# A change to a kernel

A Trainium2 kernel in raw Bass. Each change is traced through the code before it is run; then its result is given, and at the end why.

## The inputs

From the reference program:

~~~python
kernel_name = 'mk_decoder_postln_d1_seqx_r2_14f615'
~~~

The reference program's inputs, by name, type and shape:

~~~text
x: float32 [16, 512, 512]
ctx_1024: float32 [16, 512, 512]
L0_attn_Wqkv: float32 [1536, 512]
L0_attn_bqkv: float32 [1536]
L0_attn_Wproj: float32 [512, 512]
L0_attn_bproj: float32 [512]
L0_attn_scale: float32 []
L0_xattn_wqg: float32 [512]
L0_xattn_bqg: float32 [512]
L0_xattn_wkg: float32 [512]
L0_xattn_bkg: float32 [512]
L0_xattn_wvg: float32 [512]
L0_xattn_bvg: float32 [512]
L0_xattn_wql: float32 [512]
L0_xattn_bql: float32 [512]
L0_xattn_wkl: float32 [512]
L0_xattn_bkl: float32 [512]
L0_xattn_wvl: float32 [512]
L0_xattn_bvl: float32 [512]
L0_xattn_wp: float32 [512]
L0_xattn_bp: float32 [512]
L0_ffn_Wr: float32 [512, 8]
L0_ffn_br: float32 [8]
L0_ffn_W1: float32 [8, 512, 2048]
L0_ffn_b1: float32 [8, 2048]
L0_ffn_W2: float32 [8, 2048, 512]
L0_ffn_b2: float32 [8, 512]
~~~

## The kernel

This version passes the check below. Parts that the changes do not touch are left out, as marked.

~~~python
import numpy as np
import concourse.bass as bass
from concourse import mybir
from contextlib import ExitStack
F32 = mybir.dt.float32
F32R = mybir.dt.float32r
U32 = mybir.dt.uint32
ALU = mybir.AluOpType
ACT = mybir.ActivationFunctionType
AX = mybir.AxisListType
P = 128
NB = 16
T = 512
C = 512
CC = C // P
TT = T // P
HD = 32
NH = C // HD
XH = 4
# ... lines 20 to 22 left out
SEG = P // TT
SUM = 32
EPS_DEN = 0.001
EPS_LN = 1e-05
XSCALE = float(C) ** -0.5
HALVES = 2 * FC
JOBS = 3 * CC
NQ = 3
NR = 2
NW = 4
NX = 3
# ... lines 34 to 39 stand in the diff
    due = min(batch * per + n, NB * per)
    return due if due > 0 else None
def inside(b):
    return 0 <= b < NB
def rank(b):
    return min(b, BY_DMA.start)
def routed(b):
    return min(b, LOGITS_BY_DMA.start)
def plan(usual, *first):
    return np.array(list(first) + [usual] * (NB - len(first)))
def at(i, h, slot):
    return next((b for b in range(max(i - 3, 0), min(i + 2, NB)) if slot[b] == HALVES * (i - b) + h), None)
# ... lines 52 to 57 left out
JOB = [plan(*p) for p in ((0, 0, -12, -13), (1, 1, -10, -11), (2, 3, -5, -11), (4, 5, -3, -9), (5, 7, -1, -8), (6, 8, 0, -6), (10, 11, 2, 6), (11, 12, 2, 7), (12, 13, 4, 8), (14, 15, 5, 9), (15, 16, 8, 12), (16, 17, 9, 13))]
# ... lines 59 to 66 left out
HIGH = plan(22, 20, 21, 23)
LOW = plan(23, 21, 23, 25)
PROJECT = plan(25, 23, 25, 26)
# ... lines 70 to 72 left out
GRAM = plan(33)
SCORES = plan(34, 33)
CTX_ROW = plan(35, 33, 36)
KEEP_CSUM = plan(28)
LOAD_CSUM = plan(31)
X_SUM = plan(36, 34, 37)
EXPS = plan(39, 36, 40)
WEIGH = plan(40, 37, 43)
TURN = plan(43, 41, 46)
KEEP_CONST = plan(42)
LOAD_CONST = plan(45)
ADD_CONST = plan(47)
CONST = plan(44, 43, 47)
ATTEND = plan(45, 43, 48)
NORM_2 = plan(51, 51, 53)
MEAN = plan(54, 53, 57)
GATHER = plan(55)
ROUTE = plan(56, 54, 59)
CHOOSE = plan(57, 57, 58)
# ... lines 92 to 97 stand in the diff
        def sb(name, shape, dt=F32):
            return ctx.enter_context(nc.sbuf_tensor(name, shape, dt))
# ... lines 100 to 106 stand in the diff
        diag = sb("diag", [P, 2, XH, P], F32R)
        xT_raw = sb("xT_raw", [P, CC, T])
# ... lines 109 to 114 left out
        X = [sb(f"x{n}", [P, TT, C]) for n in range(NX)]
        ctx_tok = sb("ctx_tok", [P, TT, C])
        y = ctx_tok
        ctx_T = sb("ctx_T", [P, CC, T])
        e_f, r_f = sb("e_f", [P, T]), sb("r_f", [P, T])
        k_sum, kv_sum, q = sb("k_sum", [P, T]), sb("kv_sum", [P, T]), sb("q", [P, T])
        rows = sb("rows", [P, 8, C])
# ... lines 122 to 125 left out
        const_b = sb("const_b", [P, C])
        x_sum = sb("x_sum", [P, C])
# ... lines 128 to 142 left out
        neg_max, neg_scaled, e_sum, e_rec, e_rec2, k_const = (
            sb(n, [P, 2, XH]) for n in ("neg_max", "neg_scaled", "e_sum", "e_rec", "e_rec2", "k_const"))
# ... lines 145 to 150 stand in the diff
        stats, mv = sb("stats", [P, 3, TT, 6]), sb("mv", [P, 3, TT, 2])
        var_e, rstd, neg_m, shift = (sb(n, [P, 3, TT]) for n in ("var_e", "rstd", "neg_m", "shift"))
        M0, M1, M2, H_PS = (ctx.enter_context(nc.psum_tensor(n, [P, 512], F32)) for n in ("m0", "m1", "m2", "h_ps"))
        acc = [ctx.enter_context(nc.psum_tensor(f"acc{t}", [P, C], F32)) for t in range(TT)]
        AB = [M0, M1]
        den_ps = M0[:, 0:P]
        by_head = M2[:, :].rearrange("p (h e) -> p h e", h=XH)
        col_ps = M2[:, 0:XH * SUM].rearrange("p (h e) -> p h e", h=XH)
# ... lines 159 to 165 stand in the diff
        wq_in = [sem(f"wq_in{s}") for s in range(NQ)]
        xT_in, xT1_in, xtok_in, ctx_in, ctxT_in = sem("xT_in"), sem("xT1_in"), sem("xtok_in"), sem("ctx_in"), sem("ctxT_in")
        xT0_in = [sem(f"xT0_in{t}") for t in range(CC)]
        xhi_done, xlo_done = sem("xhi_done"), sem("xlo_done")
        k_mm, v_mm, q_mm = sem("k_mm"), sem("v_mm"), sem("q_mm")
        ek_done, eq_done = sem("ek_done"), sem("eq_done")
        k_done, kv_done, kc_done = sem("k_done"), sem("kv_done"), sem("kc_done")
        kvc_done, q_done, qk_done, num_done = sem("kvc_done"), sem("q_done"), sem("qk_done"), sem("num_done")
# ... lines 174 to 179 stand in the diff
        rstd_done = [sem(f"rstd{n}_done") for n in range(3)]
        nm_done = [sem(f"nm{n}_done") for n in range(3)]
# ... lines 182 to 185 left out
        g_mm, sx_mm, c_mm, cb_done = sem("g_mm"), sem("sx_mm"), sem("c_mm"), sem("cb_done")
# ... lines 187 to 191 left out
        aT_mm, kb_mm, aT_done, kb_done, x1c_done = (sem(n) for n in ("aT_mm", "kb_mm", "aT_done", "kb_done", "x1c_done"))
        out_mm, res2_done = sem("out_mm"), sem("res2_done")
        xsum_done, x2sum_done = sem("xsum_done"), sem("x2sum_done")
        mean_mm, part_done, route_mm, logit_done, top_done, found_done, idx_done = (
            sem(n) for n in ("mean_mm", "part_done", "route_mm", "logit_done", "top_done", "found_done", "idx_done"))
# ... lines 197 to 201 left out
        up_mm, h_done, hhi_done, hlo_done, down_mm, acc_mm = (
            sem(n) for n in ("up_mm", "h_done", "hhi_done", "hlo_done", "down_mm", "acc_mm"))
# ... lines 204 to 209 stand in the diff
            return (acc if a == 1 or a == 2 and j < EARLY else AB)[j % 2]
        def out_bank(c, t):
            return (acc[2], acc[3], H_PS, M2)[t] if c == 0 else M2
        def tr_bank(b, j):
            return (M2, acc[2], acc[3], M0)[j] if b == 0 else (M2, M0, M1, M2)[j]
# ... lines 215 to 218 left out
        def numer(a):
            return X[NX - 1] if a == 1 else y
        def qk(a):
            return raw[:, :, :].rearrange("p r (s n) -> p (r s) n", s=2) if a == 1 else xT_raw
        def y_hi(a):
            return x2T_hi if a == 1 else xT_hi
        def y_lo(a):
# ... lines 226 to 228 left out
        def staged(j):
            return (raw_q, X[1], ctx_T)[j // 4][:, j % 4, :]
        def held(j):
            if j < NQ:
                return wq[:, j, :, :, :].rearrange("p s t n -> p (s t n)")
            if j < NQ + 2 * NW:
                return (we_hi, we_lo)[(j - NQ) // NW][:, (j - NQ) % NW, :]
            return h_hi[:, :, :].rearrange("p t n -> p (t n)")
        def up_bank(b, f):
            if b == 0 and f == 1:
                return acc[3]
            return (H_PS, M0, M1, M2)[f - LAST] if b == NB - 1 and f >= LAST else H_PS
        def h_part(usual, last, b, f):
            return last[:, f - LAST, :] if b == NB - 1 and f >= LAST else usual[:, f % 2, :]
        block = ctx.enter_context(nc.Block())
        MADE = 11
        head_ps = H_PS[:, :].rearrange("p (t c) -> p t c", t=CC)
        zeros = s_a[:, 1, :, :].rearrange("p h e -> p (h e)")
# ... lines 247 to 253 stand in the diff
                sp.dma_start(wq_dram[j], held(j).bitcast(F32)).then_inc(wq_st[j % NQ], 16)
            def load_job(a, j):
                if (due := upto(a, CC, j // 3) if j >= NQ else upto(a - 1, CC, CC)) is not None:
                    sp.wait_ge(JOB_MM[j % NQ], due)
# ... lines 258 to 263 stand in the diff
                    load_raw(0)
            load_raw(1)
# ... lines 266 to 269 left out
            for j in range(3, JOBS):
# ... lines 271 to 273 left out
            sp.dma_start(X[NX - 1][:, :, :].rearrange("p t n -> p (t n)"), d["w_proj"]).then_inc(wp_in, 16)
            sp.dma_start(X[0][:, :, :], d["x_tok"][0]).then_inc(xtok_in, 16)
            sp.dma_start(rows[:, :, :], d["rows"].broadcast_to([P, 8, C])).then_inc(consts_in, 16)
            sp.dma_start(wr[:, :], d["wr"]).then_inc(consts_in, 16)
            sp.dma_start(br[:, :], d["br"]).then_inc(consts_in, 16)
            for i in range(NB + 3):
                for h in range(HALVES):
                    for j, slot in enumerate(JOB):
                        if (a := at(i, h, slot)) is not None:
                            if a == 0:
# ... lines 284 to 290 stand in the diff
                            sp.wait_ge(norm_done, TT * z + TT)
                            sp.dma_start(out[z], X[z % NX][:, :, :]).then_inc(stored, 16)
                        else:
# ... lines 294 to 299 stand in the diff
                        if a == 1:
                            sp.wait_ge(wqlo_done, JOBS)
                        if a == NX - 1:
                            sp.wait_ge(g_mm, 2)
                        sp.dma_start(X[a % NX][:, :, :], d["x_tok"][a]).then_inc(xtok_in, 16)
                    if (a := at(i, h, LOAD_XT)) is not None and a > 0 and inside(a + 1):
# ... lines 306 to 313 stand in the diff
                            sp.wait_ge(out_mm, due)
                        if (due := upto(a - 1, XH, XH)) is not None:
                            sp.wait_ge(csum_done, due)
                        if a == 0:
                            sp.wait_ge(wqlo_done, JOBS)
# ... lines 319 to 334 left out
        def _(pool):
# ... lines 336 to 359 left out
            def rstd_of_tile(t):
                z, one = NB - 1, slice(t, t + 1)
# ... lines 362 to 381 left out
            def mix(i, h):
# ... lines 383 to 405 left out
                for t in range(TT):
                    if (c := at(i, h, ADD_CONST + t)) is not None and c in BY_DMA:
                        pool.wait_ge(const_in, 16 * (c - BY_DMA.start + 1))
                        pool.wait_ge(res2_done, TT * c + t + 1)
                        pool.tensor_tensor(X[c % NX][:, t, :], X[c % NX][:, t, :], const_b[:, :], ALU.add).then_inc(x1c_done, 1)
                if (c := at(i, h, CONST + 1)) is not None and c > 0 and c not in BY_DMA:
# ... lines 412 to 414 left out
                    for t in range(TT):
                        pool.tensor_tensor(X[c % NX][:, t, :], X[c % NX][:, t, :], const_b[:, :], ALU.add).then_inc(x1c_done, 1)
                if (a := at(i, h, LOAD_X + 1)) is not None:
                    pool.wait_ge(xtok_in, 16 * a + 16)
                    pool.dma_start(X[a % NX][:, :, :], d["b_proj"].broadcast_to([P, TT, C]), accum_op=ALU.add).then_inc(xb_done, 16)
# ... lines 420 to 425 left out
                if (a := at(i, h, CTX_SUM + 1)) is not None and a not in BY_DMA:
# ... lines 427 to 429 left out
                    if a > 1:
# ... lines 431 to 437 stand in the diff
                for h in range(HALVES):
                    mix(i, h)
# ... lines 440 to 451 stand in the diff
                    act.wait_ge(k_done, CC * a + cc + 1)
                ps = bank(a, 3 * cc + 2 * n)
                act.activation(e_f[:, :], ps[:, :], ACT.Exp, bias=sb_qkv[:, col:col + 1], scale=scale[:, 0:1]).then_inc(done, 1)
                act.activation(r_f[:, :], ps[:, :], ACT.Relu, bias=sb_qkv[:, col:col + 1], scale=scale[:, 0:1]).then_inc(done, 1)
            def split_x(a):
                act.wait_ge(xT_in, 16 * a - 16)
                if (due := upto(a - 1 if a > 2 else 0, TT, TT)) is not None:
                    act.wait_ge(proj_mm, due)
                for n in range(2):
                    act.activation(xT_hi[:, 2 * n:2 * n + 2, :], xT_raw[:, 2 * n:2 * n + 2, :], ACT.Copy).then_inc(xhi_done, 1)
            def normalise(n, b):
                x = X[b % NX]
# ... lines 464 to 469 left out
                                   scale=rstd[:, n, t:t + 1]).then_inc((x1_done, x2_done, norm_done)[n], 1)
# ... lines 471 to 476 stand in the diff
                    act.wait_ge(av_done, due)
# ... lines 478 to 480 left out
            def split_x2(b, j):
                act.wait_ge(tr_mm, CC * b + j + 1)
                if b == 0:
                    act.wait_ge(proj_mm, 2 * TT)
                if (due := upto(b - 1, FC, FC)) is not None:
                    act.wait_ge(up_mm, due)
                act.activation(x2T_hi[:, j, :], tr_bank(b, j)[:, :], ACT.Copy).then_inc(x2hi_done, 1)
            def split_w(g):
# ... lines 489 to 491 left out
                elif g == 0:
                    act.wait_ge(q_mm, 2 * CC)
                    for n in range(NQ):
                        act.wait_ge(wq_st[n], 16 * CC)
                act.activation(we_hi[:, g % NW, :], raw[:, g % NR, :], ACT.Copy).then_inc(whi_done, 1)
# ... lines 497 to 510 left out
            def mix(i, h):
# ... lines 512 to 557 left out
                if (e := at(i, h, GATHER)) is not None and e in LOGITS_BY_DMA:
                    act.wait_ge(part_done, e + 1)
# ... lines 560 to 564 left out
                if at(i, h, JOB[8]) == 0:
                    act.wait_ge(made, MADE)
                    act.activation(ones_r[:, :], ones[:, :], ACT.Copy).then_inc(masks_done, 1)
                    act.wait_ge(heads_mm, 1)
                    act.activation(head_all[:, :, :], head_ps, ACT.Copy).then_inc(masks_done, 1)
                    act.activation(rden_all[:, :], zeros, ACT.Copy).then_inc(masks_done, 1)
                    act.wait_ge(masks_done, 3)
                if at(i, h, DEN) == 0:
                    act.wait_ge(wp_in, 16)
                    act.activation(wp_hi[:, :, :].rearrange("p t n -> p (t n)"),
                                   X[NX - 1][:, :, :].rearrange("p t n -> p (t n)"), ACT.Copy).then_inc(wphi_done, 1)
                if (c := at(i, h, NORM_2)) is not None:
                    normalise(1, c)
                if (a := at(i, h, RALL)) is not None:
                    act.wait_ge(rden_done, 3 * a + 3)
                    if (due := upto(a - 1, CC, CC)) is not None:
                        act.wait_ge(rb_mm, due)
                    for s in range(TT):
# ... lines 583 to 591 stand in the diff
                        act.wait_ge(diag_done, a)
                    elif a > BY_DMA.start:
                        act.wait_ge(csum_st, 16 * (a - BY_DMA.start))
                    if (due := upto(a - 2, TT, TT)) is not None:
                        act.wait_ge(x1c_done, due)
                    for hd in range(XH):
                        if (due := upto(a, XH, hd)) is not None:
                            act.wait_ge(csum_done, due)
                        act.activation(const_b[:, :], ctx_T[:, hd, :], ACT.Copy,
                                       accum_out=c_col[:, hd:hd + 1]).then_inc(csum_done, 1)
                if at(i, h, SPLIT_1) == 0:
                    act.wait_ge(xT1_in, 32)
                    act.activation(x2T_hi[:, 0:2, :], hid[:, :, :], ACT.Copy).then_inc(xhi_done, 1)
                    act.activation(x2T_hi[:, 2:4, :], x1_rest, ACT.Copy).then_inc(xhi_done, 1)
                if (a := at(i, h, SPLIT_X)) is not None and a > 0 and inside(a + 1):
# ... lines 607 to 630 left out
        def _(dve):
# ... lines 632 to 668 left out
            def numerator(a, cc):
                dve.wait_ge(q_done, CC * a + cc + 1)
                dve.wait_ge(kvc_done, CC * a + cc + 1)
                if a == 1:
                    dve.wait_ge(wplo_done, 1)
                elif a > 1:
                    dve.wait_ge(g_mm, a if a > 2 else 1)
                dve.tensor_tensor(numer(a)[:, cc, :], q[:, :], kv_sum[:, :], ALU.mult).then_inc(num_done, 1)
            def denominator(a):
# ... lines 678 to 686 left out
                dve.scalar_tensor_tensor(rden[:, :], den[:, :].bitcast(F32), low_rows[:, 0:1], rden[:, :],
                                         ALU.mult, ALU.add).then_inc(rden_done, 1)
            def times_reciprocal(a, cc):
                dve.wait_ge(rb_mm, CC * a + cc + 1)
                dve.wait_ge(num_done, CC * a + cc + 1)
                dve.tensor_tensor(numer(a)[:, cc, :], numer(a)[:, cc, :], AB[(cc + 1) % 2][:, :], ALU.mult).then_inc(y_done, 1)
# ... lines 693 to 698 stand in the diff
                else:
                    dve.wait_ge((res1_done, res2_done, res3_done)[n], TT * b + t + 1)
                if (due := upto(b - 1, TT, TT)) is not None:
                    dve.wait_ge(mv_done[n], due)
                dve.bn_stats(stats[:, n, t, :], X[b % NX][:, t, :]).then_inc(st_done[n], 1)
            def moments(n, b, tiles=range(TT)):
                for t in tiles:
                    dve.wait_ge(st_done[n], TT * b + t + 1)
                    if t == 0:
                        if (due := upto(b - 1, 1, 1)) is not None:
                            dve.wait_ge(shift_done[n], due)
                    dve.bn_aggr(mv[:, n, t, :], stats[:, n, t, :]).then_inc(mv_done[n], 1)
                some = slice(tiles[0], tiles[-1] + 1)
                dve.wait_ge(mv_done[n], TT * b + some.stop)
                dve.tensor_scalar(var_e[:, n, some], mv[:, n, some, 1], EPS_LN, None, ALU.add).then_inc(ve_done[n], 1)
                dve.tensor_scalar(neg_m[:, n, some], mv[:, n, some, 0], -1.0, None, ALU.mult).then_inc(nm_done[n], 1)
            def normalise_rest(n):
                dve.wait_ge(shift_done[n], 1)
                for t in range(2, TT):
                    dve.tensor_scalar(X[0][:, t, :], X[0][:, t, :], rstd[:, n, t:t + 1], shift[:, n, t:t + 1],
                                      ALU.mult, ALU.add).then_inc((x1_done, x2_done)[n], 1)
            def residual1(a, t):
                dve.wait_ge(proj_mm, TT * a + t + 1)
# ... lines 722 to 857 left out
            def mix(i, h):
# ... lines 859 to 869 left out
                for j, slot in enumerate(JOB):
                    if (a := at(i, h, slot + 1)) is not None:
                        cc, part = divmod(j, 3)
# ... lines 873 to 898 left out
                for t in range(TT):
                    if (c := at(i, h, ATTEND + 1 + t)) is not None:
                        residual2(c, t)
                        if c not in BY_DMA:
                            statistics(1, c, t)
                            if t == TT - 1:
                                moments(1, c)
                for t in range(TT):
                    if (c := at(i, h, ADD_CONST + t)) is not None and c in BY_DMA:
                        statistics(1, c, t)
                        if t == TT - 1:
                            moments(1, c)
                if at(i, h, SPLIT_1 + 2) == 0:
                    dve.wait_ge(xhi_done, CC + 2)
                    dve.tensor_tensor(x2T_lo[:, 2:4, :], x1_rest, x2T_hi[:, 2:4, :].bitcast(F32), ALU.subtract).then_inc(xlo_done, 1)
                if (a := at(i, h, DEN + 1)) is not None:
                    denominator(a)
                if at(i, h, DEN + 1) == 0:
                    dve.wait_ge(wphi_done, 1)
                    dve.tensor_tensor(wp_lo[:, :, :], X[NX - 1][:, :, :], wp_hi[:, :, :].bitcast(F32), ALU.subtract).then_inc(wplo_done, 1)
                for n in range(2):
# ... lines 920 to 938 stand in the diff
                if at(i, h, NORM_1) == 0:
# ... lines 940 to 942 left out
                if (a := at(i, h, SPLIT_X + 1)) is not None and a > 0 and inside(a + 1):
# ... lines 944 to 947 left out
            for t in range(CC):
                dve.wait_ge(xhi_done, t + 1)
                dve.tensor_tensor(xT_lo[:, t, :], xT_raw[:, t, :], xT_hi[:, t, :].bitcast(F32), ALU.subtract).then_inc(xlo_done, 1)
# ... lines 951 to 960 left out
            dve.reduce_sum(low_rows[:, :], low_set[:, :], AX.X).then_inc(preset, 1)
# ... lines 962 to 980 left out
        def _(pe):
# ... lines 982 to 989 left out
            def qkv(a, cc, part):
# ... lines 991 to 1010 left out
                for t in range(CC):
# ... lines 1012 to 1016 left out
                    last = pe.matmul(bank(a, j)[:, :], w[:, 0, t, :], x_lo[:, t, :], start=False, stop=(t == CC - 1))
                last.then_inc(JOB_MM[part], 1)
            def denominator(a):
# ... lines 1020 to 1023 left out
                for cc in range(CC):
                    for s in range(TT):
                        last = pe.matmul(M0[s * SEG:s * SEG + SEG, 0:P], head_sum[:, cc, :], qk(a)[:, cc, s * P:s * P + P],
                                         start=(cc == 0), stop=(cc == CC - 1))
                last.then_inc(den_mm, 1)
            def spread_reciprocal(a, cc):
# ... lines 1030 to 1034 left out
                if cc >= 2:
                    pe.wait_ge(y_done, CC * a + cc - 1)
                pe.matmul(AB[(cc + 1) % 2][:, :], head_all[:, cc, :], rden_all[:, :], start=True, stop=True).then_inc(rb_mm, 1)
            def project(a, t):
                if t == 0 and a == 0:
                    pe.wait_ge(wplo_done, 1)
                if t < 2:
                    pe.wait_ge(y_done, CC * a + 3 + t)
                else:
                    pe.wait_ge(res1_done, TT * a + t - 1)
                ts = slice(t * P, t * P + P)
                ps = AB[(t + 1) % 2][:, :]
                for j in range(CC):
                    if t == 0:
                        pe.wait_ge(ylo_done, CC * a + j + 1)
                    pe.matmul(ps, y_hi(a)[:, j, ts], wp_hi[:, j, :], start=(j == 0), stop=False)
# ... lines 1051 to 1056 stand in the diff
                if (due := upto(c - 1, TT, TT)) is not None:
                    pe.wait_ge(res2_done, due)
                if (due := upto(c - 1, CC, CC)) is not None:
                    pe.wait_ge(x2lo_done, due)
                for h in range(XH):
                    hs = slice(h * P, h * P + P)
                    for t in range(TT):
                        last = pe.matmul(by_head[:, h, :], X[c % NX][:, t, hs], context(c)[:, t, hs], start=(t == 0), stop=(t == TT - 1))
                last.then_inc(g_mm, 1)
            def ctx_sums(c):
# ... lines 1067 to 1069 left out
                pe.matmul(row_bank(c), ones_r[:, :], diag[:, 0, :, :], start=True, stop=False)
                pe.matmul(row_bank(c), ones_r[:, :], diag[:, 1, :, :], start=False, stop=True).then_inc(c_mm, 1)
            def x_sums(c):
# ... lines 1073 to 1080 left out
                for h in range(XH):
                    for t in range(TT if c == 0 else 1):
                        for k in range(0, P, SEG):
                            ks = slice(h * P + k, h * P + k + SEG)
                            last = pe.matmul(col_ps[k:k + SEG, h, :], X[0][:, t, ks] if c == 0 else x_sum[:, ks], ones[:, 0:SUM],
                                             start=(t == 0), stop=(c > 0 or t == TT - 1))
                last.then_inc(sx_mm, 1)
            def means(e):
# ... lines 1089 to 1091 left out
                for t in range(TT if e == 0 else 1):
                    if e == 0:
                        pe.wait_ge(x2_done, t + 1)
                    for j in range(CC):
                        js = slice(j * P, j * P + P)
                        last = pe.matmul(mean_ps[j * SEG:j * SEG + SEG, :], ones[:, 0:SEG], X[0][:, t, js] if e == 0 else x_sum[:, js],
# ... lines 1098 to 1104 left out
            def attention_T(c):
                pe.wait_ge(asum_done, c + 1)
                pe.wait_ge(sx_done, c + 1)
                for h in range(XH):
                    last = pe.transpose(M2[:, h * P:h * P + P], a_v[:, 0, h, :], ident[:, :])
                last.then_inc(aT_mm, 1)
            def constant_rows(c, t):
                ps = out_bank(c, t)[:, :].rearrange("p (h e) -> p h e", h=XH)
# ... lines 1113 to 1118 left out
            def attend(c, t):
# ... lines 1120 to 1126 left out
                ps = out_bank(c, t)
                for h in range(XH):
                    last = pe.matmul(ps[:, h * P:h * P + P], ctx_T[:, h, t * P:t * P + P], aT[:, h, :], start=(c > 0 or h == 0),
                                     stop=(c > 0))
                if c == 0:
                    if t == 0:
                        pe.wait_ge(diag2_done, 1)
                    last = constant_rows(c, t)
                last.then_inc(out_mm, 1)
            def transpose_x2(b, j):
                if j == 0:
                    pe.wait_ge(x2_done, TT * b + TT)
                    if b in LOGITS_BY_DMA:
                        pe.wait_ge(part_done, b + 1)
                    else:
# ... lines 1142 to 1147 stand in the diff
                if b > 0 and j == 3:
                    pe.wait_ge(x2lo_done, CC * b + 1)
                for t in range(TT):
                    last = pe.transpose(tr_bank(b, j)[:, t * P:t * P + P], X[b % NX][:, t, j * P:j * P + P], ident[:, :])
                last.then_inc(tr_mm, 1)
            def up(b, f):
# ... lines 1154 to 1162 left out
                ps = up_bank(b, f)[:, :]
                for j in range(CC):
                    js = slice(j * P, j * P + P)
# ... lines 1166 to 1169 left out
                    last = pe.matmul(ps, we_lo[:, g % NW, js], x2T_hi[:, j, :], start=False, stop=(j == CC - 1))
                last.then_inc(up_mm, 1)
            def down(b, f):
# ... lines 1173 to 1175 left out
                for t in range(TT):
# ... lines 1177 to 1188 left out
                    for n, (hx, wx) in enumerate(((h_hi, we_hi), (h_hi, we_lo), (h_lo, we_hi))):
                        last = pe.matmul(acc[t][:, :], hx[:, f % 2, ts], wx[:, g % NW, C:], start=(f == 0 and n == 0),
# ... lines 1191 to 1194 left out
            def down_last():
                b = NB - 1
                early = [(t, f) for t in range(2) for f in range(LAST, FC - 1)] + [(t, FC - 1) for t in range(2)]
                for t, f in early + [(t, f) for t in range(2, TT) for f in range(LAST, FC)]:
# ... lines 1199 to 1203 left out
                    for n, (hx, wx) in enumerate(((xT_hi, we_hi), (xT_hi, we_lo), (xT_lo, we_hi))):
                        last = pe.matmul(acc[t][:, :], hx[:, f - LAST, ts], wx[:, g % NW, C:], start=False,
# ... lines 1206 to 1208 left out
            def mix(i, h):
# ... lines 1210 to 1246 left out
                    route(c)
                if (c := at(i, h, FFN - 1)) is not None:
# ... lines 1249 to 1256 stand in the diff
            for cc in range(CC):
                for s in range(TT):
                    last = pe.matmul(head_ps[s * SEG:s * SEG + SEG, cc, :], head_sum[:, cc, :], ident[:, :], start=True, stop=True)
            last.then_inc(heads_mm, 1)
            keep_busy(M2, 1)
# ... lines 1262 to 1271 left out
def kernel(**inputs):
# ... lines 1273 to 1286 left out
    wq, wk, wv = np.split(g["L0_attn_Wqkv"], 3, axis=0)
# ... lines 1288 to 1319 left out
~~~

## The check

Each version is built for the chip and then run in the instruction-level simulator with its race detector on. The run must end, and the outputs must be finite and agree with the reference within bounds. A version can fail by a data race, a semaphore race, a deadlock, NaN or inf, wrong values, a read of memory that it has not written, or a refusal by the build. The simulator fills memory that was never written with NaN and refuses most reads of bytes that still belong to an earlier tile. The race detector takes semaphore waits and drains, with what follows from them, as order. Queue order serves between TensorE's matmuls and transposes, except in the row-tile case below; on another engine it does not order a compute instruction's write after an earlier compute instruction's read, whatever the distance. It also counts as data races, when nothing orders them, two engines on one PSUM bank and 32-partition quadrant, reads included; two matmuls from different row tiles of one tiling mode into one bank and quadrant; and two Pool instructions in which different Q7 cores both read or both write the same 16 partitions, the cores being counted from each operand's start partition. A wait on an engine's compute instruction covers its earlier compute instructions. Most reads of SBUF or PSUM bytes last written under another tensor's name are refused, padding included.

## Change 1, to the kernel above

~~~diff
--- before.py
+++ after.py
@@ -34,6 +34,18 @@
 EARLY = 6
 AHEAD = 8
 LAST = FC - 4
+SEVEN = range(5, NB)
+RING = 4
+Q = C // 2
+A11, A12, A22, S1, S2, S3, S4 = range(7)
+LEFT = (A11, A12, A22, S2, S1, S3, S4)
+B11, B21, T4, T2, T1, T3, B22 = range(7)
+PRODUCTS = ((0, 1), (2,), (3, 4), (5, 6))
+RINGS = (14, 15, 16, 17)
+PREP = {"load": (3, 17), "combine T1": (3, 20), "load B22": (3, 21), "combine T2": (3, 24), "hi T1": (3, 26), "lo T1": (3, 27), "store T1": (3, 29),
+        "combine T4": (4, 17), "hi T2": (4, 18), "lo T2": (4, 19), "store T2": (4, 20),
+        "hi T4": (4, 22), "lo T4": (4, 23), "store T4": (4, 25),
+        "combine T3": (4, 28), "hi T3": (4, 29), "lo T3": (4, 30), "store T3": (4, 31), "store plain": (2, 20)}
 LOGITS_BY_DMA = range(2, NB - 1)
 BY_DMA = range(3, NB - 1)
 def upto(batch, per, n):
@@ -92,6 +104,7 @@
 FFN = plan(64, 62)
 def build(nc, d, out):
     wq_dram = nc.dram_tensor("wq_scratch", [JOBS, P, 2 * CC * P], F32, kind="Internal").ap()
+    wp_dram = nc.dram_tensor("wp_scratch", [7, P, 2, 2, Q], F32, kind="Internal").ap()
     csum_dram = nc.dram_tensor("csum_scratch", [NB, C], F32, kind="Internal").ap()
     const_dram = nc.dram_tensor("const_scratch", [NB, C], F32, kind="Internal").ap()
     with ExitStack() as ctx:
@@ -100,7 +113,8 @@
         def sem(name):
             return ctx.enter_context(nc.semaphore(name))
         wq = sb("wq", [P, NQ, 2, CC, P], F32R)
-        wp_hi, wp_lo = sb("wp_hi", [P, CC, C], F32R), sb("wp_lo", [P, CC, C], F32R)
+        wp = sb("wp", [P, 2, CC, C], F32R)
+        wp_hi, wp_lo = wp[:, 0, :, :], wp[:, 1, :, :]
         raw = sb("raw", [P, NR, 2 * C])
         we_hi, we_lo = sb("we_hi", [P, NW, 2 * C], F32R), sb("we_lo", [P, NW, 2 * C], F32R)
         raw_q = raw[:, :, :].rearrange("p r (s n) -> p (r s) n", s=2)
@@ -145,6 +159,7 @@
         k_all, k_all2 = sb("k_all", [P, XH]), sb("k_all2", [P, XH])
         by_expert, part_logits = sb("by_expert", [P, P]), sb("part_logits", [P, 1])
         logits, top, found = sb("logits", [1, NE]), sb("top", [1, NE]), sb("found", [1, NE], U32)
+        mixed = sb("mixed", [P, 2, C])
         logit_row, logit_sum = sb("logit_row", [1, P]), sb("logit_sum", [1, NE])
         idx = sb("idx", [1, NB], U32)
         b1 = sb("b1", [P, 2, FC])
@@ -159,7 +174,7 @@
         mean_ps, route_ps = M2[:, 0:P], M2[0:1, 0:NE]
         made, masks_done, preset, heads_mm = sem("made"), sem("masks_done"), sem("preset"), sem("heads_mm")
         small_in, consts_in = sem("small_in"), sem("consts_in")
-        rq_in = [sem(f"rq_in{j}") for j in range(JOBS)]
+        w_in = [sem(f"w_in{j}") for j in range(JOBS)]
         wp_in, wphi_done, wplo_done = sem("wp_in"), sem("wphi_done"), sem("wplo_done")
         wqhi_done, wqlo_done = sem("wqhi_done"), sem("wqlo_done")
         wq_st = [sem(f"wq_st{s}") for s in range(NQ)]
@@ -174,6 +189,8 @@
         den_mm, den_max, rden_done, rall_done, rb_mm = (sem(n) for n in ("den_mm", "den_max", "rden_done", "rall_done", "rb_mm"))
         y_done, yhi_done, ylo_done = sem("y_done"), sem("yhi_done"), sem("ylo_done")
         proj_mm, xb_done, res1_done = sem("proj_mm"), sem("xb_done"), sem("res1_done")
+        sum_done, seven_mm, add_done, p1_done, late_done = (sem(n) for n in ("sum_done", "seven_mm", "add_done", "p1_done", "late_done"))
+        t_done, wp_st = sem("t_done"), sem("wp_st")
         st_done = [sem(f"st{n}_done") for n in range(3)]
         mv_done = [sem(f"mv{n}_done") for n in range(3)]
         ve_done = [sem(f"ve{n}_done") for n in range(3)]
@@ -204,6 +221,31 @@
         b2_done, res3_done, stored = [sem("b2_done0"), sem("b2_done1")], sem("res3_done"), sem("stored")
         JOB_MM = (k_mm, v_mm, q_mm)
         x1_rest = a_v[:, :, :, :].rearrange("p v h e -> p v (h e)")
+        def before(a):
+            return a - SEVEN.start
+        def now(i, h, what):
+            return (i, h) == PREP[what]
+        def highs(a, n):
+            return CC * SEVEN.start + 7 * before(a) + n if a in SEVEN else CC * a + n
+        lows = highs
+        def quarter(x, k, n):
+            return x[:, 2 * k:2 * k + 2, Q * n:Q * n + Q]
+        def piece(a, b, low):
+            if b in (S1, S2, S3):
+                return wq[:, b - S1, low, :, :].rearrange("p t n -> p (t n)").rearrange("p (k n) -> p k n", k=2)
+            k, i = {A11: (0, 0), A12: (1, 0), A22: (1, 1), S4: (0, 1)}[b]
+            return quarter((y_lo if low else y_hi)(a), k, i)
+        def ring(r):
+            flat = wp[:, :, :, :].rearrange("p s t n -> p (s t n)")
+            return flat[:, 4 * Q * r:4 * Q * r + 4 * Q].rearrange("p (s k n) -> p s k n", s=2, k=2)
+        mix_a, mix_b = mixed[:, 0, :], mixed[:, 1, :]
+        diag_hi, diag_lo = (diag[:, n, :, :].rearrange("p h e -> p (h e)") for n in (1, 0))
+        def halves(x):
+            return x.rearrange("p (m n) -> p m n", m=2)
+        def raw_sum(b):
+            return halves({S1: k_sum, S2: kv_sum, S3: e_f, S4: q}[b][:, :])
+        def product_bank(o):
+            return (M0, M1, M2)[o % 3]
         def by_column(row):
             return row.rearrange("(h p) -> p h", h=XH)
         def bank(a, j):
@@ -247,7 +289,7 @@
         @block.sync
         def _(sp):
             def load_raw(j):
-                sp.dma_start(staged(j), d["w_qkv"][j]).then_inc(rq_in[j], 16)
+                sp.dma_start(staged(j), d["w_qkv"][j]).then_inc(w_in[j], 16)
             def store_job(j):
                 sp.wait_ge(wqhi_done, j + 1)
                 sp.wait_ge(wqlo_done, j + 1)
@@ -258,6 +300,54 @@
                 if a == 2:
                     sp.wait_ge(wq_st[j % NQ], 16 * CC)
                 sp.dma_start(wq[:, j % NQ, :, :, :].rearrange("p s t n -> p (s t n)").bitcast(F32), wq_dram[j]).then_inc(wq_in[j % NQ], 16)
+            def load_ring(a, o):
+                n = 7 * before(a) + o
+                if n < RING:
+                    sp.wait_ge(proj_mm, TT * SEVEN.start)
+                    sp.wait_ge(wp_st, 16 * 14)
+                else:
+                    k, p = divmod(n - RING, 7)
+                    if p < 6:
+                        sp.wait_ge(seven_mm, 6 * k + p + 1)
+                    else:
+                        sp.wait_ge(proj_mm, TT * (SEVEN.start + k + 1))
+                sp.dma_start(ring(n % RING).rearrange("p s k n -> p (s k n)").bitcast(F32),
+                             wp_dram[o].rearrange("p s k n -> p (s k n)")).then_inc(w_in[n % RING], 16)
+            def load_block(to, k, n):
+                src = d["w_proj"].rearrange("p (t n) -> p t n", t=CC)
+                sp.dma_start(to.rearrange("p (k n) -> p k n", k=2), quarter(src, k, n)).then_inc(wp_in, 16)
+            def store_block(o):
+                for p, part in enumerate((diag_hi, diag_lo)):
+                    sp.dma_start(wp_dram[o, :, p, :, :].rearrange("p k n -> p (k n)"), part.bitcast(F32)).then_inc(wp_st, 16)
+            def prepare(i, h):
+                if now(i, h, "store plain"):
+                    sp.wait_ge(wplo_done, 1)
+                    for o, (k, n) in ((B11, (0, 0)), (B21, (1, 0)), (B22, (1, 1))):
+                        for p, half_of in enumerate((wp_hi, wp_lo)):
+                            sp.dma_start(wp_dram[o, :, p, :, :], quarter(half_of, k, n).bitcast(F32)).then_inc(wp_st, 16)
+                if now(i, h, "load"):
+                    sp.wait_ge(kb_mm, 2)
+                    sp.wait_ge(c_mm, 3)
+                    load_block(mix_a, 0, 1)
+                    load_block(mix_b, 0, 0)
+                if now(i, h, "load B22"):
+                    sp.wait_ge(t_done, 1)
+                    load_block(mix_a, 1, 1)
+                if now(i, h, "store T1"):
+                    sp.wait_ge(wplo_done, 2)
+                    store_block(T1)
+                    load_block(mix_b, 1, 0)
+                if now(i, h, "store T2"):
+                    sp.wait_ge(wplo_done, 3)
+                    store_block(T2)
+                    load_block(mix_a, 1, 1)
+                if now(i, h, "store T4"):
+                    sp.wait_ge(wplo_done, 4)
+                    store_block(T4)
+                    load_block(mix_b, 0, 1)
+                if now(i, h, "store T3"):
+                    sp.wait_ge(wplo_done, 5)
+                    store_block(T3)
             for t in range(CC):
                 sp.dma_start(xT_raw[:, t, :], d["xT"][0, :, t, :]).then_inc(xT0_in[t], 16)
                 if t == 0:
@@ -284,7 +374,7 @@
                                 store_job(j)
                             if a > 1 and j + NQ < JOBS:
                                 load_job(a, j + NQ)
-                            if a > 0 and inside(a + 1) and j + NQ >= JOBS:
+                            if a > 0 and inside(a + 1) and j + NQ >= JOBS and a not in SEVEN:
                                 load_job(a + 1, j + NQ - JOBS)
                     if (z := at(i, h, FFN + 45)) is not None:
                         if z < NB - 1:
@@ -294,6 +384,19 @@
                             for t in range(TT):
                                 sp.wait_ge(norm_done, TT * z + t + 1)
                                 sp.dma_start(out[z, :, t, :], X[z % NX][:, t, :]).then_inc(stored, 16)
+                    prepare(i, h)
+                    for n, some in ((0, (4, 5)), (1, (6,))):
+                        if (a := at(i, h, PROJECT + n)) is not None and a in SEVEN:
+                            for o in some:
+                                load_ring(a, o)
+                    for n, some in ((2, (0, 1)), (3, (2,))):
+                        if (a := at(i, h, PROJECT + n)) is not None and a in SEVEN and inside(a + 1):
+                            sp.wait_ge(seven_mm, 6 * before(a) + 3 + n)
+                            for j in some:
+                                load_job(a + 1, j)
+                    for o in range(RING):
+                        if (a := at(i, h, plan(RINGS[o]))) is not None and a in SEVEN:
+                            load_ring(a, o)
                     if (a := at(i, h, LOAD_X)) is not None and a > 0:
                         if (due := upto(a - NX, 16, 16)) is not None:
                             sp.wait_ge(stored, due)
@@ -306,8 +409,13 @@
                         sp.wait_ge(den_mm, a + 1 if a > 1 else 1)
                         sp.dma_start(xT_raw[:, :, :], d["xT"][a + 1]).then_inc(xT_in, 16)
                     if (a := at(i, h, LOAD_CTX)) is not None:
-                        sp.wait_ge(yhi_done, CC * a + CC)
-                        sp.wait_ge(ylo_done, CC * a + CC)
+                        if a in SEVEN:
+                            sp.wait_ge(yhi_done, highs(a, 3))
+                            sp.wait_ge(ylo_done, lows(a, 3))
+                            sp.wait_ge(sum_done, 4 * before(a) + 4)
+                        else:
+                            sp.wait_ge(yhi_done, CC * a + CC)
+                            sp.wait_ge(ylo_done, CC * a + CC)
                         sp.dma_start(context(a)[:, :, :], d["ctx_tok"][a]).then_inc(ctx_in, 16)
                     if (a := at(i, h, LOAD_CTXT)) is not None:
                         if (due := upto(a - 1, TT, TT)) is not None:
@@ -431,7 +539,16 @@
                         pool.wait_ge(kb_mm, rank(a) - 1)
                     if a > 0:
                         pool.wait_ge(diag2_done, rank(a))
+                    if a >= BY_DMA.stop:
+                        pool.wait_ge(wp_st, 16 * 14)
                     diagonal(c_col, 2 * rank(a), diag_done)
+                if (a := at(i, h, PROJECT + 2)) is not None and a in SEVEN:
+                    pool.wait_ge(add_done, 7 * before(a) + 5)
+                    pool.tensor_tensor(quarter(X[a % NX], 0, 1), quarter(X[a % NX], 0, 1), halves(mix_b), ALU.add).then_inc(late_done, 1)
+                if (a := at(i, h, PROJECT + 3)) is not None and a in SEVEN:
+                    pool.wait_ge(add_done, 7 * before(a) + 7)
+                    for n in range(2):
+                        pool.tensor_tensor(quarter(X[a % NX], 1, n), quarter(X[a % NX], 1, n), halves(mix_a), ALU.add).then_inc(late_done, 1)
                 if (a := at(i, h, NORM_1)) is not None:
                     rstd_of(0, a)
             for i in range(NB + 3):
@@ -440,12 +557,14 @@
         @block.scalar
         def _(act):
             def split_job(j):
-                act.wait_ge(rq_in[j], 16)
+                act.wait_ge(w_in[j], 16)
                 act.activation(held(j)[:, 0:C], staged(j), ACT.Copy).then_inc(wqhi_done, 1)
             def feature(a, cc, n):
                 mm, done, col = ((k_mm, ek_done, CC + cc), (q_mm, eq_done, cc))[n]
                 act.wait_ge(mm, CC * a + cc + 1)
                 if n == 0:
+                    if cc == 0 and a - 1 in SEVEN:
+                        act.wait_ge(ylo_done, lows(a - 1, 7))
                     if (due := upto(a, CC, cc)) is not None:
                         act.wait_ge(q_done, due)
                 else:
@@ -471,6 +590,22 @@
             def high_part(a, cc):
                 act.wait_ge(y_done, CC * a + cc + 1)
                 act.activation(y_hi(a)[:, cc, :], numer(a)[:, cc, :], ACT.Copy).then_inc(yhi_done, 1)
+            def high_block(a, b):
+                k = before(a)
+                if b in (A11, A12, A22):
+                    act.wait_ge(y_done, CC * a + (2 if b == A11 else 4))
+                    raw_b = quarter(numer(a), *{A11: (0, 0), A12: (1, 0), A22: (1, 1)}[b])
+                else:
+                    act.wait_ge(sum_done, 4 * k + {S3: 1, S1: 2, S2: 3, S4: 4}[b])
+                    raw_b = raw_sum(b)
+                act.activation(piece(a, b, 0), raw_b, ACT.Copy).then_inc(yhi_done, 1)
+            def prepare(i, h):
+                for n, (what, summed) in enumerate((("hi T1", mix_b), ("hi T2", mix_a), ("hi T4", mix_b), ("hi T3", mix_a))):
+                    if now(i, h, what):
+                        act.wait_ge(t_done, n + 1)
+                        if n > 0:
+                            act.wait_ge(wp_st, 16 * (6 + 2 * n))
+                        act.activation(diag_hi, summed, ACT.Copy).then_inc(wphi_done, 1)
             def exps(c, v):
                 act.wait_ge(nmax_done, 2 * c + v + 1)
                 if (due := upto(c - 1, 4 * XH, 4 * XH)) is not None:
@@ -583,9 +718,22 @@
                         rows_s = slice(s * SEG, s * SEG + SEG)
                         act.activation(rden_all[rows_s, s * P:s * P + P], rden[rows_s, :], ACT.Copy).then_inc(rall_done, 1)
                 for n in range(2):
-                    if (a := at(i, h, HIGH + n)) is not None:
+                    if (a := at(i, h, HIGH + n)) is not None and a not in SEVEN:
                         high_part(a, 2 * n)
                         high_part(a, 2 * n + 1)
+                for n, some in enumerate(((A11,), (A12, A22), (S1, S2), (S3, S4))):
+                    if (a := at(i, h, HIGH + n)) is not None and a in SEVEN:
+                        for b in some:
+                            high_block(a, b)
+                if (a := at(i, h, PROJECT)) is not None and a in SEVEN:
+                    k = before(a)
+                    act.wait_ge(seven_mm, 6 * k + 1)
+                    if k > 0:
+                        act.wait_ge(late_done, 3 * k)
+                    else:
+                        act.wait_ge(wplo_done, 5)
+                    act.activation(mix_a, product_bank(0)[:, :], ACT.Copy).then_inc(p1_done, 1)
+                prepare(i, h)
                 if (a := at(i, h, CTX_SUM)) is not None:
                     act.wait_ge(ctxT_in, 16 * a + 16)
                     if 0 < a <= BY_DMA.start:
@@ -693,6 +841,81 @@
             def low_part(a, cc):
                 dve.wait_ge(yhi_done, CC * a + cc + 1)
                 dve.tensor_tensor(y_lo(a)[:, cc, :], numer(a)[:, cc, :], y_hi(a)[:, cc, :].bitcast(F32), ALU.subtract).then_inc(ylo_done, 1)
+            def combine(a, b):
+                y_a = numer(a)
+                if b == S3:
+                    dve.wait_ge(y_done, CC * a + 2)
+                    dve.wait_ge(q_mm, CC * a + CC)
+                    one, two, op = quarter(y_a, 0, 0), quarter(y_a, 0, 1), ALU.subtract
+                if b == S1:
+                    dve.wait_ge(y_done, CC * a + 4)
+                    one, two, op = quarter(y_a, 0, 1), quarter(y_a, 1, 1), ALU.add
+                if b == S2:
+                    dve.wait_ge(sum_done, 4 * before(a) + 2)
+                    one, two, op = raw_sum(S1), quarter(y_a, 0, 0), ALU.subtract
+                if b == S4:
+                    dve.wait_ge(sum_done, 4 * before(a) + 3)
+                    one, two, op = quarter(y_a, 1, 0), raw_sum(S2), ALU.subtract
+                dve.tensor_tensor(raw_sum(b), one, two, op).then_inc(sum_done, 1)
+            def low_block(a, b):
+                dve.wait_ge(yhi_done, highs(a, b + 1))
+                if b in (A11, A12, A22):
+                    raw_b = quarter(numer(a), *{A11: (0, 0), A12: (1, 0), A22: (1, 1)}[b])
+                else:
+                    dve.wait_ge(sum_done, 4 * before(a) + 4)
+                    raw_b = raw_sum(b)
+                dve.tensor_tensor(piece(a, b, 1), raw_b, piece(a, b, 0).bitcast(F32), ALU.subtract).then_inc(ylo_done, 1)
+            def add_product(a, o, i, n, after):
+                k = before(a)
+                if after:
+                    dve.wait_ge(add_done, 7 * k + after)
+                dve.wait_ge(seven_mm, 6 * k + o + 1)
+                x = quarter(X[a % NX], i, n)
+                dve.tensor_tensor(x, halves(product_bank(o)[:, :]), x, ALU.add).then_inc(add_done, 1)
+            def add_products(a, t):
+                k = before(a)
+                if t == 0:
+                    dve.wait_ge(xb_done, 16 * a + 16)
+                    add_product(a, 0, 0, 0, 0)
+                    add_product(a, 1, 0, 0, 1)
+                if t == 1:
+                    add_product(a, 2, 1, 0, 0)
+                if t == 2:
+                    dve.wait_ge(seven_mm, 6 * k + 4)
+                    dve.wait_ge(p1_done, k + 1)
+                    if k > 0:
+                        dve.wait_ge(late_done, 3 * k)
+                    dve.tensor_tensor(mix_b, product_bank(3)[:, :], mix_a, ALU.add).then_inc(add_done, 1)
+                    add_product(a, 4, 0, 1, 0)
+                    add_product(a, 4, 1, 1, 0)
+                if t == 3:
+                    dve.wait_ge(seven_mm, 6 * k + 6)
+                    dve.wait_ge(add_done, 7 * k + 4)
+                    dve.tensor_tensor(mix_a, product_bank(5)[:, :], mix_b, ALU.add).then_inc(add_done, 1)
+                    dve.wait_ge(proj_mm, TT * a + TT)
+                    dve.wait_ge(late_done, 3 * k + 1)
+                    x = quarter(X[a % NX], 0, 1)
+                    dve.tensor_tensor(x, halves(product_bank(6)[:, :]), x, ALU.add).then_inc(res1_done, TT)
+            def prepare(i, h):
+                if now(i, h, "combine T1"):
+                    dve.wait_ge(wp_in, 16 * 3)
+                    dve.tensor_tensor(mix_b, mix_a, mix_b, ALU.subtract).then_inc(t_done, 1)
+                if now(i, h, "combine T2"):
+                    dve.wait_ge(wp_in, 16 * 4)
+                    dve.wait_ge(t_done, 1)
+                    dve.tensor_tensor(mix_a, mix_a, mix_b, ALU.subtract).then_inc(t_done, 1)
+                if now(i, h, "combine T4"):
+                    dve.wait_ge(wp_in, 16 * 5)
+                    dve.wait_ge(t_done, 2)
+                    dve.tensor_tensor(mix_b, mix_b, mix_a, ALU.subtract).then_inc(t_done, 1)
+                if now(i, h, "combine T3"):
+                    dve.wait_ge(wp_in, 16 * 7)
+                    dve.tensor_tensor(mix_a, mix_a, mix_b, ALU.subtract).then_inc(t_done, 1)
+                for n, (what, summed) in enumerate((("lo T1", mix_b), ("lo T2", mix_a), ("lo T4", mix_b), ("lo T3", mix_a))):
+                    if now(i, h, what):
+                        dve.wait_ge(wphi_done, n + 2)
+                        dve.wait_ge(t_done, max(n + 1, 2))
+                        dve.tensor_tensor(diag_lo, summed, diag_hi.bitcast(F32), ALU.subtract).then_inc(wplo_done, 1)
             def statistics(n, b, t):
                 if n == 1 and b in BY_DMA:
                     dve.wait_ge(x1c_done, TT * (b - 1) + t + 1)
@@ -920,19 +1143,47 @@
                     if (a := at(i, h, SPREAD + n)) is not None:
                         times_reciprocal(a, 2 * n)
                         times_reciprocal(a, 2 * n + 1)
+                        if n == 1 and a in SEVEN:
+                            combine(a, S3)
                 if (c := at(i, h, MEAN)) is not None:
                     logit_parts(c)
-                if (a := at(i, h, LOW)) is not None:
+                if (a := at(i, h, LOW)) is not None and a not in SEVEN:
                     for cc in range(CC):
                         low_part(a, cc)
+                if (a := at(i, h, LOW)) is not None and a in SEVEN:
+                    low_block(a, A11)
+                    low_block(a, A12)
+                    combine(a, S1)
+                    combine(a, S2)
+                if (a := at(i, h, LOW + 1)) is not None and a in SEVEN:
+                    combine(a, S4)
+                    low_block(a, A22)
+                if (a := at(i, h, LOW + 2)) is not None and a in SEVEN:
+                    low_block(a, S1)
+                    low_block(a, S2)
+                prepare(i, h)
                 if (c := at(i, h, CHOOSE)) is not None and c not in LOGITS_BY_DMA:
                     choose(c)
                 for t in range(TT):
-                    if (a := at(i, h, PROJECT + 1 + t)) is not None:
+                    if (a := at(i, h, PROJECT + 1 + t)) is not None and a not in SEVEN:
                         residual1(a, t)
                         statistics(0, a, t)
                         if t == TT - 1:
                             moments(0, a)
+                for t in range(TT):
+                    if (a := at(i, h, PROJECT + t)) is not None and a in SEVEN:
+                        add_products(a, t)
+                        if t == 1:
+                            low_block(a, S3)
+                            low_block(a, S4)
+                        if t == 3:
+                            statistics(0, a, 0)
+                            statistics(0, a, 1)
+                if (a := at(i, h, PROJECT + 4)) is not None and a in SEVEN:
+                    dve.wait_ge(late_done, 3 * before(a) + 3)
+                    statistics(0, a, 2)
+                    statistics(0, a, 3)
+                    moments(0, a)
                 if at(i, h, SPLIT_1 + 1) == 0:
                     dve.wait_ge(xhi_done, CC + 1)
                     dve.tensor_tensor(x2T_lo[:, 0:2, :], hid[:, :, :], x2T_hi[:, 0:2, :].bitcast(F32), ALU.subtract).then_inc(xlo_done, 1)
@@ -1051,6 +1302,31 @@
                     pe.matmul(ps, y_hi(a)[:, j, ts], wp_lo[:, j, :], start=False, stop=False)
                     last = pe.matmul(ps, y_lo(a)[:, j, ts], wp_hi[:, j, :], start=False, stop=(j == CC - 1))
                 last.then_inc(proj_mm, 1)
+            def product(a, o):
+                k, n = before(a), 7 * before(a) + o
+                b, ps = LEFT[o], product_bank(o)
+                pe.wait_ge(ylo_done, lows(a, b + 1))
+                pe.wait_ge(w_in[n % RING], 16 * (n // RING + 2))
+                if o < 2:
+                    pe.wait_ge(y_done, CC * a + CC)
+                if o == 2:
+                    pe.wait_ge(part_done, a)
+                if o == 3:
+                    pe.wait_ge(p1_done, k + 1)
+                if o > 2:
+                    pe.wait_ge(add_done, 7 * k + o - 2)
+                for m in range(2):
+                    ms = slice(m * P, m * P + P)
+                    for t in range(2):
+                        hi, lo = piece(a, b, 0)[:, t, ms], piece(a, b, 1)[:, t, ms]
+                        w_hi, w_lo = ring(n % RING)[:, 0, t, :], ring(n % RING)[:, 1, t, :]
+                        pe.matmul(ps[:, m * Q:m * Q + Q], hi, w_hi, start=(t == 0), stop=False)
+                        pe.matmul(ps[:, m * Q:m * Q + Q], hi, w_lo, start=False, stop=False)
+                        last = pe.matmul(ps[:, m * Q:m * Q + Q], lo, w_hi, start=False, stop=(t == 1))
+                if o < 6:
+                    last.then_inc(seven_mm, 1)
+                else:
+                    last.then_inc(proj_mm, TT)
             def gram(c):
                 pe.wait_ge(x1_done, TT * c + TT)
                 pe.wait_ge(ctx_in, 16 * c + 16)
@@ -1142,6 +1418,8 @@
                         pe.wait_ge(logit_done, b + 1)
                 if b == 0 and j == 3:
                     pe.wait_ge(res1_done, 2 * TT)
+                if j == 0 and b + 1 in SEVEN:
+                    pe.wait_ge(add_done, 7 * before(b + 1) + 7)
                 if b > 0 and j in (1, 2):
                     if (due := upto(b + 1, TT, TT + 1 - j)) is not None:
                         pe.wait_ge(res1_done, due)
@@ -1249,8 +1527,12 @@
                     for j in range(3):
                         transpose_x2(c, j)
                 for t in range(TT):
-                    if (a := at(i, h, PROJECT + t)) is not None:
+                    if (a := at(i, h, PROJECT + t)) is not None and a not in SEVEN:
                         project(a, t)
+                for t, some in enumerate(PRODUCTS):
+                    if (a := at(i, h, PROJECT - 1 + t)) is not None and a in SEVEN:
+                        for o in some:
+                            product(a, o)
             pe.wait_ge(made, 2)
             keep_busy(H_PS, 6)
             pe.wait_ge(made, MADE)
~~~

### Trace

1. Hunks in order.
   - Constants: SEVEN=range(5,16), RING, product tables, PREP slots.
   - `wp_dram`; `wp` merged from `wp_hi`/`wp_lo`; new `mixed` (4 KiB per partition).
   - `rq_in` becomes `w_in`; new semaphores sum_done, seven_mm, add_done, p1_done, late_done, t_done, wp_st.
   - Helpers: highs, quarter, piece, ring, product_bank (M0, M1, M2).
   - SP: load_ring, block loads and stores, moved `load_job` calls, LOAD_CTX waits.
   - Pool: late adds into X, and a wp_st wait before the last `diagonal`.
   - ACT: high_block, prepare, a copy of bank 0 into mix_a.
   - DVE: combine, low_block, add_products, prepare.
   - PE: product, and a transpose wait.

2. Algebra. LEFT pairs with the B list as A11·B11, A12·B21, A22·T4, S2·T2, S1·T1, S3·T3, S4·B22. T1=B12−B11, T2=B22−T1, T4=B21−T2, T3=B22−B12. S1=A21+A22, S2=S1−A11, S3=A11−A21, S4=A12−S2. C11=P0+P1; mix_b=P0+P3; mix_a=mix_b+P5; C12=mix_b+P4+P6; C21=mix_a+P2; C22=mix_a+P4. With T4 negated, these are the Winograd sums, so the values agree.

3. Preparation counts. wp_st: 6 plain stores plus 4×2 is 14, as `16 * 14` asks. ACT waits `16 * (6 + 2 * n)`: 8, 10, 12 stores before it rewrites diag_hi. wp_in: 1 initial load, then 3, 4, 5 and 7 are waited for. Could the sixth load fill the wait for 80? It follows `wplo_done, 3`, and lo T2 follows combine T4 on DVE, which has already passed that wait. diag is free at the start: "load" waits kb_mm 2 and c_mm 3, and ACT inherits this through t_done. Pool's later rewrite for batch 15 waits wp_st. These hold.

4. Ring. wp holds 4096 elements per partition, four rings of 1024. `w_in[0..3]` holds 16 from the start, so n=0 waits 32, n=4 waits 48, n=7 (slot 3) waits 48. Load n=4 waits seven_mm 1, n=10 waits proj_mm 24, and the first four wait proj_mm 20. Each reuse follows the product that read the slot. Closed.

5. Left operands. highs(5,1)=21 follows 20 counts from batches 0–4. yhi order A11, A12, A22, S1, S2, S3, S4 matches `b + 1`, and ylo order is the same. Is wq still read when S1 overwrites it? Combine S3 waits `q_mm, CC * a + CC`; ACT waits sum_done 2, which covers S3. Reloading wq waits seven_mm 6k+5 for slots 0 and 1, and 6k+6 for slot 2. e_f for the next batch waits ylo 7. Closed.

6. Product banks, TensorE against readers. Products use M0, M1, M2, M0, M1, M2, M0. Product 3 waits p1_done k+1 and add_done 7k+1; product 4 waits 7k+2; product 5, 7k+3; product 6, 7k+4. Each matches the DVE read of that bank. M2's earlier mean is covered by `part_done, a`. The following transposes wait add_done +7 and res1_done. No TensorE write meets a reader.

7. Two readers of bank M0. ACT at PROJECT: `act.wait_ge(seven_mm, 6 * k + 1)`, then `late_done, 3 * k` or `wplo_done, 5`, then `act.activation(mix_a, product_bank(0)[:, :], ACT.Copy).then_inc(p1_done, 1)`. DVE at PROJECT, t==0: `dve.wait_ge(xb_done, 16 * a + 16)`, then add_product(a, 0, 0, 0, 0): `seven_mm, 6 * k + 1`, then a tensor_tensor over `halves(product_bank(0)[:, :])`. Both read all 512 columns of M0 in all four quadrants. Is there an order between them?
   - DVE after ACT: DVE first waits p1_done at t==2, two slots later. Its last yhi wait before the add is for S2 (count 5), which ACT issues a slot before the copy; S3 and S4 are waited for only at t==1, after the add. xb_done comes from a Pool DMA that does not depend on this copy.
   - ACT after DVE: late_done 3k concerns batch a−1, and high_block waits y_done and sum_done only. add_done is never waited for by ACT in the printed path between the product and the copy.
   
   For a=5: seven_mm 1 releases ACT, and the same value releases DVE; DVE's add carries add_done 1, ACT's copy p1_done 1, and product 3 joins the two only afterwards. For a=10 (k=5) both wait 31, and for a=15 (k=10) both wait 61. Nothing printed orders the pair in any batch of SEVEN.

   The Trainium skill's PSUM page says ScalarE and VectorE on one bank and quadrant at once collide, reads against reads included, and the check counts that as a data race. The suspicion stands.

8. Remaining places. X adds: Pool waits add_done 7k+5 then 7k+7; DVE's last C12 add waits late 3k+1; statistics for tiles 2 and 3 wait late 3k+3. mix_b's rewrite waits late 3k, and at k=0 p1_done carries wplo_done 5. The slots advance consistently (products 24–27, adds 25–28, Pool 27–28), so no cycle appears. The Pool operands are SBUF, and each DVE add takes one PSUM input. Those are in order.

9. Weighing. Arithmetic, counts and buffer reuse hold. The one open place is the unordered pair of ScalarE and VectorE reads of M0 after the first product, first met at batch 5 and repeated in every later batch. The lack of order does not depend on the schedule, so the forecast is that the race detector reports a PSUM bank conflict.

Verdict before the run: it fails with a data race (chance of passing: 8 in 100).

### Result

The version failed with a data race.

~~~text
PsumBankConflict: PSUM bank conflict (core 0): Activation READ(m0) and the earlier DVE READ(m0) both use PSUM bank 0, partitions 0-31, and nothing orders them: the earlier instruction is DVE instruction #844 and engine Activation is only synchronized with DVE instructions through #839.
Prior Instruction I-10186 : DVE TensorTensor wait:S[seven_mm]>=1 out=[dt.float32@x2_set:[[2048, 128], [512, 2], [1, 256]]] in=[dt.float32@m0_set:[[512, 128], [1, 512]], dt.float32@x2_set:[[2048, 128], [512, 2], [1, 256]]] op=AluOpType.add  update:S[add_done]++1
Current Instruction I-4963 : ACT Activation wait:S[wplo_done]>=5 out=[dt.float32@mixed_set:[[1024, 128], [1, 512]]] in=[dt.float32@m0_set:[[512, 128], [1, 512]], 0, 1, 0] func=ActivationFunctionType.Copy  update:S[p1_done]++1
~~~

## Trying a fix

Step 7 found it. The message's DVE #844, the TensorTensor waiting `seven_mm` 1, is product 0's first add; Activation, synchronized only through #839, is the `mix_a` copy signalling `p1_done`. Moving DVE's `p1_done` wait to t==0 orders both `m0` reads in every SEVEN batch.

~~~diff
--- before.py
+++ after.py
@@ -877,4 +877,5 @@
                 if t == 0:
                     dve.wait_ge(xb_done, 16 * a + 16)
+                    dve.wait_ge(p1_done, k + 1)
                     add_product(a, 0, 0, 0, 0)
                     add_product(a, 1, 0, 0, 1)
@@ -883,5 +884,4 @@
                 if t == 2:
                     dve.wait_ge(seven_mm, 6 * k + 4)
-                    dve.wait_ge(p1_done, k + 1)
                     if k > 0:
                         dve.wait_ge(late_done, 3 * k)
~~~

The first add now follows the copy of its own batch: count k + 1 is that copy's. The copy needs product 0, the previous batch's late adds or `wplo_done` 5, none of which needs this add, so no cycle is printed. The next `p1_done` increment follows this wait through `late_done`. The main risks are an ACT wait in left-out lines before the copy, and a second race that the first one hid. Chance of passing: 72 in 100.

The patched version passed the check.

The pass confirms that the moved `p1_done` wait orders the two reads of M0 in the simulator and that no second fault was hidden behind the first; the patched version was not run on a chip. The patch cures the fault. It gives up the freedom of DVE's first add to run before ACT's copy, and what DVE queues behind that add is held back with it. No other printed place needs mending.

## Why change 1 failed

The rule that decides the case comes from the check's text: two engines on one PSUM bank and 32-partition quadrant, reads included, need an order. Before the change, the printed projection path had no `mix_a` copy on ACT, so no printed ACT line read a projection result beside DVE.

A chip would be harmed if the reads overlapped (not run): the Trainium skill's PSUM page measures ScalarE-read with VectorE-read on one bank and quadrant as a collision, with wrong data and status 1004.

The trace in hindsight. Step 7 decided it, and its finding holds. The values 31 and 61 for k of 5 and 10 recount correctly, as do the fourteen stores of step 3 and the ring waits of 32 and 48 in step 4. Step 7 rests partly on ACT and DVE lines left out; the message settles that doubt for batch 5. Its claim for the later batches was not reached in the failing run, though the printed waits have the same form there. The patched version, which differs only in where DVE waits for `p1_done`, also supports the closures of steps 2 to 6 and 8 in the simulator.

To carry over. When a change puts accesses of two engines, reads included, on one PSUM bank and 32-partition quadrant, check that waits, directly or through other engines, order one access after the other's completion. Waiting for the same matmul count leaves two readers unordered, and even two reads collide if they overlap in time.
